# A change to a kernel

A Trainium2 kernel in raw Bass for eight cores. Each change is traced through the code before it is run; then its result is given, and at the end why.

## The inputs

From the reference program:

~~~python
kernel_name = 'mk_adaln_d1_jaxref_2048_075c8a'
~~~

The reference program's inputs, by name, type and shape, before any split over the cores:

~~~text
L0_attn_x: float32 [4, 2048, 2048]
L0_attn_wq: float32 [2048, 2048]
L0_attn_wk: float32 [2048, 2048]
L0_attn_wv: float32 [2048, 2048]
L0_attn_wo: float32 [2048, 2048]
L0_ffn_w1: float32 [8192, 2048]
L0_ffn_w2: float32 [8192, 2048]
L0_ffn_w3: float32 [2048, 8192]
L0_c: float32 [4, 2048]
L0_wmod: float32 [2048, 12288]
~~~

## The kernel

This version passes the check below. Parts that the changes do not touch are left out, as marked.

~~~python
import math
from contextlib import ExitStack
import numpy as np
import concourse.bass as bass
import concourse.mybir as mybir
from concourse.bass_utils import run_bass_kernel_spmd
F32 = mybir.dt.float32
BF16 = mybir.dt.bfloat16
AF = mybir.ActivationFunctionType
ALU = mybir.AluOpType
AX = mybir.AxisListType
B, T, D, NH, HD = 4, 2048, 2048, 16, 128
DFF = 8192
NKC = D // 128
NFC = DFF // 128
OWN = 1024
NTT = OWN // 128
SCALE_S = 1.0 / math.sqrt(HD)
MAGIC = 12582912.0
MODV = (2, 4, 3, 5)
TWO_PI = 2.0 * math.pi
CW1 = float(np.float32(TWO_PI))
CW2 = float(np.float32(np.float64(TWO_PI) - np.float64(np.float32(TWO_PI))))
CW3 = float(np.float64(TWO_PI) - np.float64(np.float32(TWO_PI)) - np.float64(CW2))
R2PI = float(np.float32(1.0 / TWO_PI))
PI_HALF = float(np.float32(math.pi / 2))
PI_HALF_LO = float(np.float64(math.pi / 2) - np.float64(np.float32(math.pi / 2)))
PI_F = float(np.float32(math.pi))
NU = NH * NTT
def unit_items(u):
    h, i = u // 8, u % 8
    if h < 12:
        g = h // 4 + 1
        p = [("K", h + 1, t) for t in range(4)] + [("Q", h + 1, t) for t in range(2)]
        p += [("V", g, 4 * (h % 4) + t) for t in range(4)]
        place = {0: (0, 1), 1: ("a", 2), 2: (3, "m0"), 3: ("a", 4),
                 4: (5, 6), 5: ("a", 7), 6: (8, "m1"), 7: ("a", 9)}[i]
    elif h < 15:
        p = [("K", h + 1, t) for t in range(4)] + [("Q", h + 1, t) for t in range(2)]
        place = {0: (0, None), 1: ("a", 1), 2: (2, "m0"), 3: ("a", None),
                 4: (3, None), 5: ("a", 4), 6: (5, "m1"), 7: ("a", None)}[i]
    else:
        p = []
        place = {0: (None, None), 1: ("a", None), 2: ("m0", None), 3: ("a", None),
                 4: (None, None), 5: ("a", None), 6: ("m1", None), 7: ("a", None)}[i]
    out = []
    for w in place:
        if w is None or (w == "a" and u < 3):
            out.append(None)
        elif w == "a":
            out.append(("AV", (u - 3) // 2, 0))
        elif w == "m0" or w == "m1":
            out.append(("M", 2 * h + (w == "m1"), 0))
        else:
            out.append(p[w])
    return out
ITEMS = []
for tg in range(4):
    ITEMS += [("V", 0, 4 * tg + t) for t in range(4)]
    ITEMS.append(("K", 0, tg))
    if tg < 2:
        ITEMS.append(("Q", 0, tg))
for u in range(NU):
    ITEMS += [it for it in unit_items(u) if it]
ITEMS.append(("AV", 63, 0))
INDEX = {it: n for n, it in enumerate(ITEMS)}
FREED = []
for n, it in enumerate(ITEMS):
    FREED.append(n // 2 + 1)
DONE = {it: n + 1 for it, n in INDEX.items()}
ROPE_ORDER = [n for n, it in enumerate(ITEMS) if it[0] in "KQ"]
ROPED = {ITEMS[n]: m for m, n in enumerate(ROPE_ORDER)}
PIECES = [("k", 0), ("q", 0)]
for h in range(NH):
    if h < 15:
        PIECES += [("k", h + 1), ("q", h + 1)]
    PIECES += [("m", 4 * h + j) for j in range(4)]
PIECE = {pc: n for n, pc in enumerate(PIECES)}
def piece_item(n):
    kind, i = PIECES[n]
    return {"k": ("K", i, 3), "q": ("Q", i, 1), "m": ("M", i // 2, 0)}[kind]
def piece_done(n):
    return DONE[piece_item(n)]
UNIT_OF = {it: u for u in range(NU) for it in unit_items(u) if it}
PIECES_AT = {u: [n for n in range(5, len(PIECES))
                 if UNIT_OF.get(piece_item(n - 5), -1) + 1 == u] for u in range(NU)}
NABS = 128
def build(nc):
    x_d = nc.dram_tensor("x", [T, D], F32, kind="ExternalInput").ap()
    cvec_d = nc.dram_tensor("cvec", [128, NKC], F32, kind="ExternalInput").ap()
    pos_d = nc.dram_tensor("pos", [1, T], F32, kind="ExternalInput").ap()
    wmc_d = nc.dram_tensor("wmc", [8, 128, NKC, 512], F32, kind="ExternalInput").ap()
    wmr_d = nc.dram_tensor("wmr", [D, 4 * D], F32, kind="ExternalInput").ap()
    wq_d = nc.dram_tensor("wq", [NH, 128, NKC, 128], F32, kind="ExternalInput").ap()
    wk_d = nc.dram_tensor("wk", [NH, 128, NKC, 128], F32, kind="ExternalInput").ap()
    wv_d = nc.dram_tensor("wv", [4, 128, NKC, 512], F32, kind="ExternalInput").ap()
    wo_d = nc.dram_tensor("wo", [4, 128, NKC, 512], F32, kind="ExternalInput").ap()
    w1_d = nc.dram_tensor("w1", [NFC, 128, NKC * 128], F32, kind="ExternalInput").ap()
    w2_d = nc.dram_tensor("w2", [NFC, 128, NKC * 128], F32, kind="ExternalInput").ap()
    w3_d = nc.dram_tensor("w3", [4 * 16, 128, 4 * 512], F32, kind="ExternalInput").ap()
    out_d = nc.dram_tensor("out", [OWN, D], F32, kind="ExternalOutput").ap()
    y_d = nc.dram_tensor("yspill", [NH, 128, OWN], BF16, kind="Internal").ap()
    x2_d = nc.dram_tensor("x2spill", [OWN, D], F32, kind="Internal").ap()
    row_d = nc.dram_tensor("modrow", [4, D], F32, kind="Internal").ap()
    eye_d = nc.inline_tensor(np.eye(128, dtype=np.float32), "eye").ap()
    r64 = np.arange(64, dtype=np.float32)
    fr = np.stack([r64, (r64 + 32) % 64, np.where(r64 < 32, 1.0, -1.0)], 1).astype(np.float32)
    fr_d = nc.inline_tensor(np.ascontiguousarray(fr), "frow").ap()
    base = (nc.sbuf_base + 31) & ~31
    def sb(name, shape, dtype, kb):
        return nc.alloc_sbuf_tensor_at(name, shape, dtype, offset=base + int(kb * 1024)).ap()
    idf = sb("idf", [128, 128], F32, 0)
    onf = sb("onf", [128, 128], F32, 0.5)
    idb = sb("idb", [128, 128], BF16, 1)
    smat = sb("smat", [128, NKC * 32], BF16, 1.25)
# ... lines 116 to 133 left out
    ksb = sb("ksb", [128, 2 * T], BF16, 69)
    qsb = sb("qsb", [128, 2 * OWN], BF16, 77)
    vsb = sb("vsb", [128, 2 * NKC * 512], BF16, 81)
    wvb = sb("wvb", [128, NKC * 512], BF16, 113)
    wrg = sb("wrg", [128, 5 * 2048], BF16, 129)
    pex = sb("pex", [128, 2 * 2048], BF16, 149)
    ptr = sb("ptr", [128, NKC * 512], BF16, 157)
    absr = sb("absr", [128, 4 * 1024], F32, 173)
    cosT = sb("cosT", [64, T], BF16, 189)
    sinT = sb("sinT", [64, T], BF16, 193)
# ... lines 144 to 155 left out
    rp = sb("rp", [64, 1024], F32, 93)
    ysb = sb("ysb", [128, NH * OWN], BF16, 5)
    wob = [sb("wo0", [128, NKC * 512], BF16, 113), sb("wo1", [128, NKC * 512], BF16, 81),
           sb("wo2", [128, NKC * 512], BF16, 37), sb("wo3", [128, NKC * 512], BF16, 53)]
    xres = sb("xres", [128, 2 * 2048], F32, 97)
# ... lines 161 to 165 left out
    sbb = sb("sbb", [128, 2048], F32, 173)
    hff = sb("hff", [128, NFC * OWN], BF16, 5)
    q12 = sb("q12", [128, NKC * OWN], BF16, 133)
    wld = sb("wld", [128, 4 * 1024], F32, 165)
    sqacc = sb("sqacc", [128, 1024], F32, 181)
# ... lines 171 to 183 left out
    PA = nc.alloc_psum_tensor("PA", [128, 2048], F32).ap()
    PB = nc.alloc_psum_tensor("PB", [128, 1024], F32).ap()
    PC = nc.alloc_psum_tensor("PC", [128, 1024], F32).ap()
    stack = ExitStack()
    def sem(name):
        return stack.enter_context(nc.semaphore(name))
    def sems(name, n):
        return [sem("%s%d" % (name, i)) for i in range(n)]
    ld_small, x_ld, mod_ld = sem("ld_small"), sems("x_ld", 4), sems("mod_ld", 4)
    wv_ld, wr_ld, abs_ld = sem("wv_ld"), sems("wr_ld", 5), sems("abs_ld", 4)
    wo_ld, row_st, y_st, y_ld = sems("wo_ld", 4), sem("row_st"), sems("y_st", 2), sem("y_ld")
    ga_ld, cs_ld, gb_ld = sem("ga_ld"), sem("cs_ld"), sem("gb_ld")
    xr_ld, x2_st = sems("xr_ld", 2), sems("x2_st", 2)
# ... lines 197 to 199 left out
    g_free = sems("g_free", 2)
    p_rot, p_kq, v_abs = sem("p_rot"), sem("p_kq"), sem("v_abs")
    v_max, v_bias, v_gate = sem("v_max"), sem("v_bias"), sem("v_gate")
    v_rec, v_norm, v_tc, v_row = sem("v_rec"), sem("v_norm"), sem("v_tc"), sem("v_row")
# ... lines 204 to 208 left out
    a_rope, a_silu, a_std, a_ln, a_exp = (
        sem("a_rope"), sem("a_silu"), sem("a_std"), sem("a_ln"), sem("a_exp"))
    a_abs, a_std2, a_h2, a_sq2 = sem("a_abs"), sem("a_std2"), sem("a_h2"), sem("a_sq2")
    a_rt, a_qm, a_q12, a_mg, a_su, a_sqh, a_bd = (
        sem("a_rt"), sem("a_qm"), sem("a_q12"), sem("a_mg"), sem("a_su"), sem("a_sqh"), sem("a_bd"))
    p_sb, p_sq, p_init = sem("p_sb"), sem("p_sq"), sem("p_init")
    pe_mod, pe_ln, pe_g, pe_s, pe_t = (
        sem("pe_mod"), sem("pe_ln"), sem("pe_g"), sem("pe_s"), sem("pe_t"))
    pe_ws, pe_wo, pe_qt, pe_du, pe_f, pe_bd = (
        sem("pe_ws"), sem("pe_wo"), sem("pe_qt"), sem("pe_du"), sem("pe_f"), sem("pe_bd"))
    pe_f2, pe_acc = sem("pe_f2"), sem("pe_acc")
    def part(t, i, n):
        return t[:, i * n:(i + 1) * n]
    G = [part(PC, 0, 512), part(PC, 1, 512)]
    TB = [part(PB, 0, 512).bitcast(BF16), part(PB, 1, 512).bitcast(BF16)]
    LNB = [part(PA, i, 512).bitcast(BF16) for i in range(4)] + TB
# ... lines 225 to 229 left out
    ACC = [part(PA, i, 512) for i in range(4)] + [part(PB, i, 512) for i in range(2)] + G
# ... lines 231 to 234 left out
    LAST_PROJ = DONE[("Q", 15, 1)]
    mxt, amx, ainv, s3, dd, ms, rs3, m3 = [part(tok8, i, 8) for i in range(8)]
    def freed_for(items):
        need = [0, 0]
        for it in items:
            n = INDEX[it]
            need[n % 2] = max(need[n % 2], FREED[n])
        return need
    def chunk(n):
        return flat[n // 128][(n % 128) * 131072:(n % 128 + 1) * 131072].rearrange(
            "(p n) -> p n", p=128)
    def ring_of(tau, hf):
        return 3 * tau + hf if tau < 128 else 384 + 2 * (tau - 128) + hf
    def sync_program(e):
        e.dma_start(out=cvec[:, 0:NKC], in_=cvec_d[:, :]).then_inc(ld_small, 16)
        e.dma_start(out=tab[:, 0:3], in_=fr_d[:, :]).then_inc(ld_small, 16)
        e.dma_start(out=idf[:, :], in_=eye_d[:, :]).then_inc(ld_small, 16)
        e.dma_start(out=rp[:, :],
                    in_=pos_d[0:1, 0:1024].broadcast_to((64, 1024))).then_inc(ld_small, 16)
        for t in range(4):
            e.dma_start(out=part(xrg, t, 2048),
                        in_=x_d[t * 128:(t + 1) * 128, :]).then_inc(x_ld[t], 16)
        e.wait_ge(v_rope, 12)
        e.dma_start(out=rp[:, :],
                    in_=pos_d[0:1, 1024:2048].broadcast_to((64, 1024))).then_inc(ld_small, 16)
        for t in range(4, 16):
            e.wait_ge(v_xh, t - 3)
            e.dma_start(out=part(xrg, t % 4, 2048),
                        in_=x_d[t * 128:(t + 1) * 128, :]).then_inc(x_ld[t % 4], 16)
        def load_abs(n):
            e.dma_start(out=part(absr, n % 4, 1024), in_=chunk(n)).then_inc(abs_ld[n % 4], 16)
        e.wait_ge(v_xh, 16)
        e.wait_ge(pe_ln, 32)
        for n in range(4):
            load_abs(n)
        for u in range(NU):
            for n in (2 * u + 4, 2 * u + 5):
                if n < 256:
                    e.wait_ge((a_abs, v_abs)[n % 2], (n - 4) // 2 + 1)
                    load_abs(n)
            p = (u - 4) // 2
            if u >= 4 and u % 2 == 0 and p < 60:
                n = INDEX[("AV", p, 0)]
                e.wait_ge(g_free[n % 2], FREED[n])
                e.dma_start(out=y_d[p // 4, :, (p % 4) * 256:(p % 4 + 1) * 256],
                            in_=part(yst, p % 2, 256)).then_inc(y_st[p % 2], 16)
            if u % 32 == 31:
                v = u // 32
                e.wait_ge(v_row, v + 1)
                for j in range(4):
                    e.dma_start(out=row_d[v:v + 1, j * 512:(j + 1) * 512],
                                in_=modacc[32 * j:32 * j + 1, :]).then_inc(row_st, 16)
            if u == 122:
                e.wait_ge(v_norm, 121)
                e.wait_ge(row_st, 64 * 3)
                e.dma_start(out=gab[:, :],
                            in_=row_d[0:1, :].broadcast_to((128, D))).then_inc(ga_ld, 16)
                e.wait_ge(pe_g, LAST_PROJ)
                e.wait_ge(y_st[0], 16 * 30)
                e.wait_ge(y_st[1], 16 * 30)
                e.dma_start(out=ysb[:, 0:15 * OWN].rearrange("p (h t) -> p h t", h=15),
                            in_=y_d[0:15, :, :].rearrange("h p t -> p h t")).then_inc(y_ld, 16)
        e.wait_ge(pe_g, DONE[("AV", 63, 0)])
        e.dma_start(out=part(xres, 0, 2048), in_=x_d[0:128, :]).then_inc(xr_ld[0], 16)
        e.wait_ge(a_abs, NABS)
        e.wait_ge(v_abs, NABS)
        e.dma_start(out=cbb[:, :], in_=row_d[1:2, :].broadcast_to((128, D))).then_inc(cs_ld, 16)
        e.dma_start(out=sbb[:, :], in_=row_d[2:3, :].broadcast_to((128, D))).then_inc(cs_ld, 16)
        e.dma_start(out=part(xres, 1, 2048), in_=x_d[128:256, :]).then_inc(xr_ld[1], 16)
        for tt in range(NTT):
            e.wait_ge(v_x2, 2 * tt + 2)
            e.dma_start(out=x2_d[tt * 128:(tt + 1) * 128, :],
                        in_=part(xres, tt % 2, 2048)).then_inc(x2_st[tt % 2], 16)
            if tt + 2 < NTT:
                e.wait_ge(x2_st[tt % 2], 16 * (tt // 2 + 1))
                e.wait_ge(a_h2, tt + 1)
                e.dma_start(out=part(xres, tt % 2, 2048),
                            in_=x_d[(tt + 2) * 128:(tt + 3) * 128, :]).then_inc(xr_ld[tt % 2], 16)
        def slot_free(n):
            m = n - 4
            if m < 0:
                e.wait_ge(v_cb, 8)
                e.wait_ge(p_sb, 8)
            elif m < 384 and m % 3 == 2:
                e.wait_ge(a_abs, NABS + m // 3 + 1)
            elif m < 384:
                e.wait_ge(v_t, 2 * (m // 3) + m % 3 + 1)
            else:
                e.wait_ge(v_t, 256 + m - 384 + 1)
        def load_tile(tau):
            src = (w1_d, w2_d)[tau % 2][tau // 2] if tau < 128 else w3_d[tau - 128]
            for hf in range(2):
                n = ring_of(tau, hf)
                slot_free(n)
                e.dma_start(out=part(wld, n % 4, 1024),
                            in_=part(src, hf, 1024)).then_inc(w_ld[n % 4], 16)
            if tau < 128:
                n = 3 * tau + 2
                slot_free(n)
                e.dma_start(out=part(wld, n % 4, 1024),
                            in_=chunk(256 + tau)).then_inc(w_ld[n % 4], 16)
# ... lines 336 to 340 left out
        def load_x2(m):
            dgq, tt = m // 8, m % 8
            e.dma_start(out=xo[tt][:, :],
                        in_=x2_d[tt * 128:(tt + 1) * 128, dgq * 512:(dgq + 1) * 512]).then_inc(
                x2_ld[tt], 16)
        def store_out(m):
            dgq, tt = m // 8, m % 8
            e.wait_ge(v_out, m + 1)
            e.dma_start(out=out_d[tt * 128:(tt + 1) * 128, dgq * 512:(dgq + 1) * 512],
                        in_=xo[tt][:, :]).then_inc(out_st[tt], 16)
        for j in range(64):
            load_tile(128 + j)
            if j == 4:
# ... lines 354 to 356 left out
                for m in range(8):
                    load_x2(m)
            if j % 16 == 4 and j > 16:
                for tt in range(8):
                    store_out(8 * (j // 16 - 1) + tt)
                for tt in range(8):
                    e.wait_ge(out_st[tt], 16 * (j // 16))
                    load_x2(8 * (j // 16) + tt)
        for tt in range(8):
            store_out(24 + tt)
        for tt in range(8):
            e.wait_ge(out_st[tt], 16 * 4)
    def gpsimd_program(e):
        for m in range(8):
            if m >= 4:
                e.wait_ge(pe_mod, m - 3)
            e.dma_start(out=part(mring, m % 4, NKC * 512),
                        in_=wmc_d[m].rearrange("p k n -> p (k n)")).then_inc(mod_ld[m % 4], 16)
        def load_piece(n):
            kind, i = PIECES[n]
            if n >= 5:
                e.wait_ge(pe_g, piece_done(n - 5))
            if kind == "m":
                v, kc = MODV[i // 16] - 2, i % 16
                src = wmr_d[kc * 128:(kc + 1) * 128, v * D:(v + 1) * D]
            else:
                src = (wk_d if kind == "k" else wq_d)[i].rearrange("p k n -> p (k n)")
            e.dma_start(out=part(wrg, n % 5, 2048), in_=src).then_inc(wr_ld[n % 5], 16)
        def load_wv(g):
            if g:
                e.wait_ge(pe_g, DONE[("V", g - 1, 15)])
            e.dma_start(out=wvb[:, :], in_=wv_d[g].rearrange("p k n -> p (k n)")).then_inc(wv_ld, 16)
        def load_wo(c):
            e.dma_start(out=wob[c][:, :],
                        in_=wo_d[c].rearrange("p k n -> p (k n)")).then_inc(wo_ld[c], 16)
        def rotate(kind, h, t):
            n = INDEX[(kind, h, t)]
            m = ROPED[(kind, h, t)]
            src = raw[m % 2]
            cs = slice(t * 512, (t + 1) * 512)
            dst = part(ksb, h % 2, T) if kind == "K" else part(qsb, h % 2, OWN)
            e.wait_ge(g_free[n % 2], FREED[n])
            if m:
                e.wait_ge(p_kq, m)
            e.tensor_tensor(out=rt2[0:32, :], in0=src[32:64, :], in1=sinT[32:64, cs],
                            op=ALU.mult).then_inc(p_rot)
            e.tensor_tensor(out=rt2[32:64, :], in0=src[0:32, :], in1=sinT[0:32, cs],
                            op=ALU.mult).then_inc(p_rot)
            e.wait_ge(p_rot, 3 * m + 2)
            e.tensor_tensor(out=src[0:64, :], in0=src[0:64, :], in1=cosT[:, cs],
                            op=ALU.mult).then_inc(p_rot)
            e.tensor_copy(out=dst[64:128, cs], in_=src[64:128, :])
            e.wait_ge(p_rot, 3 * m + 3)
            e.tensor_tensor(out=dst[0:64, cs], in0=src[0:64, :], in1=rt2[:, :],
                            op=ALU.add).then_inc(p_kq)
        load_wv(0)
        for n in range(5):
            load_piece(n)
        for tg in range(4):
            rotate("K", 0, tg)
            if tg < 2:
                rotate("Q", 0, tg)
        for u in range(NU):
            h = u // 8
            if u % 32 == 0 and h < 12:
                load_wv(h // 4 + 1)
            for n in PIECES_AT[u]:
                load_piece(n)
            if u == 104:
                e.wait_ge(pe_g, DONE[("AV", 47, 0)])
                load_wo(0)
                load_wo(1)
            for it in unit_items(u):
                if it and it[0] in "KQ":
                    rotate(*it)
        e.wait_ge(pe_g, LAST_PROJ)
        load_wo(2)
        load_wo(3)
        e.wait_ge(cs_ld, 32)
        for tt in range(NTT):
            e.wait_ge(v_cb, tt + 1)
            e.tensor_tensor(out=h2b[tt % 2][:, :], in0=h2b[tt % 2][:, :], in1=sbb[:, :],
                            op=ALU.add).then_inc(p_sb)
        e.wait_ge(v_q, NTT)
        e.memset(sqacc[:, :], 0.0).then_inc(p_init)
        e.wait_ge(p_init, 1)
        for f in range(NFC):
            e.wait_ge(a_sqh, f + 1)
            if f:
                e.wait_ge(p_sq, f)
            e.tensor_tensor(out=sqacc[:, :], in0=sqacc[:, :], in1=ubuf[:, :],
                            op=ALU.add).then_inc(p_sq)
    def vector_program(e):
        e.memset(cst[:, 0:1], 1e-5)
        e.memset(cst[:, 1:2], 1e-6)
        e.memset(cst[:, 2:3], MAGIC)
        e.memset(tab[:, 3:4], 10000.0)
        e.memset(onf[:, :], 1.0).then_inc(v_const)
        hl2 = hl.rearrange("p (k t) -> p k t", t=2)
        e.wait_ge(a_silu, 1)
        e.tensor_copy(out=hl2[:, :, 0], in_=cvec[:, NKC:2 * NKC]).then_inc(v_hl)
        e.wait_ge(v_hl, 1)
        e.tensor_tensor(out=hl2[:, :, 1], in0=cvec[:, NKC:2 * NKC], in1=hl2[:, :, 0],
                        op=ALU.subtract).then_inc(v_hl)
        e.tensor_copy(out=smat.rearrange("p (k t) -> p k t", t=32),
                      in_=hl2[:, :, 0:1].broadcast_to((128, NKC, 32))).then_inc(v_hl)
# ... lines 463 to 465 left out
        for q in range(4):
# ... lines 467 to 488 left out
            if tb == 0:
                e.tensor_scalar_add(out=rr[:, :], in0=rr[:, :], scalar1=PI_HALF).then_inc(v_rope)
                e.wait_ge(v_rope, n + 7)
                e.tensor_scalar_add(out=rr[:, :], in0=rr[:, :], scalar1=PI_HALF_LO).then_inc(v_rope)
            else:
                e.tensor_scalar(out=ra[:, :], in0=rr[:, :], scalar1=-PI_F, scalar2=CW1,
                                op0=ALU.is_lt, op1=ALU.mult).then_inc(v_rope)
# ... lines 496 to 505 left out
        def ln_evict(m):
            tg, kp = m // 8, m % 8
            e.wait_ge(pe_ln, m + 1)
            for kc in (2 * kp, 2 * kp + 1):
                e.tensor_scalar(out=h_sb[:, kc * T + tg * 512:kc * T + (tg + 1) * 512],
                                in0=part(LNB[m % 6], kc % 2, 512), scalar1=modc[:, kc:kc + 1],
                                scalar2=modc[:, 16 + kc:17 + kc], op0=ALU.mult,
                                op1=ALU.add).then_inc(v_ln)
# ... lines 514 to 551 left out
        def add_row(i):
            n, v = INDEX[("M", i, 0)], i // 8
            e.wait_ge(pe_g, n + 1)
            if i % 8 == 0:
                if v:
# ... lines 557 to 563 left out
            if i % 8 == 7:
                e.wait_ge(g_free[n % 2], FREED[n])
                if v == 0 or v == 3:
                    ng = 4 if v else 0
                    e.tensor_scalar(out=modt[:, :], in0=modacc[:, :], scalar1=0.0, scalar2=2.0,
                                    op0=ALU.is_ge, op1=ALU.mult).then_inc(v_gate)
# ... lines 570 to 576 left out
                                        scalar1=0.25).then_inc(v_gate)
                    e.wait_ge(v_gate, ng + 4)
                    e.tensor_tensor(out=modacc[:, :], in0=modacc[:, :], in1=modt[:, :],
                                    op=ALU.mult).then_inc(v_row)
                else:
                    e.tensor_scalar_add(out=modacc[:, :], in0=modacc[:, :],
                                        scalar1=1.0 if v == 1 else 0.0).then_inc(v_row)
        def unit_evict(it):
            if it and it[0] == "M":
                add_row(it[1])
        def copy_t(u):
            for hf in range(2):
                e.wait_ge(pe_t, 2 * u + hf + 1)
                e.tensor_copy(out=ptr4[:, 8 * hf:8 * hf + 8, u % 4 * 128:(u % 4 + 1) * 128],
                              in_=TB[hf].rearrange("p (k s) -> p k s", k=8)).then_inc(v_tc)
        def abs_sum(n):
            e.wait_ge(abs_ld[n % 4], 16 * (n // 4 + 1))
            e.tensor_reduce(out=accw[:, n:n + 1], in_=part(absr, n % 4, 1024), axis=AX.X,
                            op=ALU.add, apply_absolute_value=True).then_inc(v_abs)
        for u in range(NU):
            e.wait_ge(pe_s, u + 1)
            e.tensor_reduce(out=nm[:, u % 4:u % 4 + 1], in_=PA[:, :], axis=AX.X, op=ALU.max,
                            negate=True).then_inc(v_max)
            e.wait_ge(v_max, u + 1)
            e.tensor_scalar_mul(out=nm[:, 4 + u % 4:5 + u % 4], in0=nm[:, u % 4:u % 4 + 1],
                                scalar1=SCALE_S).then_inc(v_bias)
            if u:
                unit_evict(unit_items(u - 1)[1])
            abs_sum(2 * u + 1)
            e.wait_ge(a_exp, u + 1)
            e.reciprocal(out=lsum[:, 4 + u % 4:5 + u % 4],
                         in_=lsum[:, u % 4:u % 4 + 1]).then_inc(v_rec)
            e.wait_ge(v_rec, u + 1)
            e.tensor_scalar_mul(out=part(pex, u % 2, 2048), in0=part(pex, u % 2, 2048),
                                scalar1=lsum[:, 4 + u % 4:5 + u % 4]).then_inc(v_norm)
            if u:
                copy_t(u - 1)
            unit_evict(unit_items(u)[0])
        copy_t(NU - 1)
        e.wait_ge(a_abs, NABS)
        e.wait_ge(v_abs, NABS)
        e.tensor_reduce(out=wss[:, 0:2], in_=accw[:, 0:256].rearrange("p (w n) -> p w n", w=2),
                        axis=AX.X, op=ALU.add).then_inc(v_ws)
        def residual(tt):
            xt = part(xres, tt % 2, 2048)
            e.wait_ge(xr_ld[tt % 2], 16 * (tt // 2 + 1))
            for c in range(2):
                e.wait_ge(pe_wo, 4 * tt + 2 * c + 2)
                if tt or c:
                    e.wait_ge(v_x2, 2 * tt + c)
                e.tensor_tensor(out=atmp[:, :], in0=part(PA, c, 1024), in1=part(gab, c, 1024),
                                op=ALU.mult).then_inc(v_ev)
                e.wait_ge(v_ev, 2 * tt + c + 1)
                e.tensor_tensor(out=part(xt, c, 1024), in0=part(xt, c, 1024), in1=atmp[:, :],
                                op=ALU.add).then_inc(v_x2)
            e.wait_ge(v_x2, 2 * tt + 2)
            if tt:
                e.wait_ge(v_ag2, tt)
            for c in range(4):
                i = e.bn_stats(out=st[:, c * 6:(c + 1) * 6], in_=part(xt, c, 512))
            i.then_inc(v_bn2)
            e.wait_ge(v_bn2, tt + 1)
            e.bn_aggr(out=mv[:, 0:2], in_=st[:, :]).then_inc(v_ag2)
        def token_scale(tt):
            n = 6 * tt
            e.wait_ge(p_sb, tt + 1)
            e.tensor_reduce(out=tk[:, 1:2], in_=h2b[tt % 2][:, :], axis=AX.X, op=ALU.max,
                            apply_absolute_value=True).then_inc(v_mx2)
            if tt == 0:
# ... lines 646 to 665 left out
        def quantise(tt):
            e.wait_ge(a_qm, tt + 1)
            e.tensor_scalar_add(out=qtb[tt % 2][:, :], in0=h2b[tt % 2][:, :],
                                scalar1=-MAGIC).then_inc(v_q)
            e.wait_ge(v_tk, 6 * tt + 4)
            if tt:
                e.wait_ge(pe_du, tt)
            e.tensor_scalar_mul(out=dg1[:, :], in0=idf[:, :],
                                scalar1=d1c[:, tt:tt + 1]).then_inc(v_dg)
        def put_du(tt):
            e.wait_ge(pe_du, tt + 1)
            e.tensor_copy(out=part(du1, tt, 128), in_=G[1][:, 0:128]).then_inc(v_du)
# ... lines 678 to 702 left out
        def make_tern(tau):
            if 3 <= tau < 131:
                e.wait_ge(pe_f, 2 * (tau - 3) + 2)
            elif tau >= 131 and tau % 16 == 2:
                e.wait_ge(pe_acc, 8 * ((tau - 131) // 16 + 1))
            elif tau >= 131:
                e.wait_ge(pe_f2, 15 * ((tau - 131) // 16) + (tau - 131) % 16 + 1)
            tn = part(tern, tau % 3, 2048)
# ... lines 711 to 717 left out
        def gate_mult(f):
            e.wait_ge(pe_f, 4 * f + 4)
            e.wait_ge(a_su, f + 1)
            e.tensor_tensor(out=part(hff, f, OWN), in0=ubuf[:, :], in1=U2[f % 2],
                            op=ALU.mult).then_inc(v_h)
            e.wait_ge(v_h, f + 1)
            if f:
                e.wait_ge(v_mx, 2 * f)
                e.tensor_tensor(out=mxb[:, :], in0=mxb[:, :], in1=part(hff, f, OWN),
                                op=ALU.max).then_inc(v_mx)
            else:
                e.tensor_copy(out=mxb[:, :], in_=part(hff, 0, OWN)).then_inc(v_mx)
            e.wait_ge(v_mx, 2 * f + 1)
            e.scalar_tensor_tensor(out=mxb[:, :], in0=part(hff, f, OWN), scalar=-1.0,
                                   in1=mxb[:, :], op0=ALU.mult, op1=ALU.max).then_inc(v_mx)
        make_tern(0)
        make_tern(1)
        e.wait_ge(v_du, NTT)
        for f in range(NFC):
            if f:
                gate_mult(f - 1)
            if f == NFC - 1:
                e.wait_ge(a_abs, NABS + 128)
                e.tensor_reduce(out=wss[:, 2:3], in_=accw[:, 256:384], axis=AX.X,
                                op=ALU.add).then_inc(v_ws)
# ... lines 743 to 774 left out
        def quant3(k3):
            e.tensor_tensor(out=part(qt3, k3 % 2, 1024), in0=part(hff, k3, OWN), in1=sbc[:, :],
                            op=ALU.mult).then_inc(v_qt)
            e.wait_ge(v_qt, k3 + 1)
            e.tensor_scalar(out=part(hff, k3, OWN), in0=part(qt3, k3 % 2, 1024), scalar1=MAGIC,
                            scalar2=MAGIC, op0=ALU.add, op1=ALU.subtract).then_inc(v_q3)
        def out_scale():
            e.tensor_tensor(out=dd, in0=d2c[:, :], in1=d2c[:, :], op=ALU.mult).then_inc(v_bd)
            e.wait_ge(pe_bd, 3)
            e.wait_ge(v_bd, 8)
            e.scalar_tensor_tensor(out=ms, in0=PB[:, 0:8], scalar=1.0 / DFF, in1=dd, op0=ALU.mult,
                                   op1=ALU.mult).then_inc(v_bd)
        def out_scale2():
            e.wait_ge(a_bd, 1)
            e.reciprocal(out=rs3, in_=ms).then_inc(v_bd)
            e.wait_ge(v_bd, 10)
            e.tensor_tensor(out=m3, in0=mxt, in1=rs3, op=ALU.mult).then_inc(v_bd)
            e.wait_ge(v_bd, 11)
            e.tensor_scalar(out=m3, in0=m3, scalar1=1e-5, scalar2=1.0 / 127.0, op0=ALU.max,
                            op1=ALU.mult).then_inc(v_bd)
            e.wait_ge(v_bd, 12)
            e.tensor_scalar_mul(out=m3, in0=m3, scalar1=wsm[:, 2:3]).then_inc(v_bd)
            e.wait_ge(v_bd, 13)
            e.wait_ge(gb_ld, 16)
        def finish(m):
            dgq, tt = m // 8, m % 8
            e.wait_ge(pe_acc, m + 1)
            e.scalar_tensor_tensor(out=part(etmp, m % 2, 512), in0=ACC[tt], scalar=m3[:, tt:tt + 1],
                                   in1=part(gbb, dgq, 512), op0=ALU.mult,
                                   op1=ALU.mult).then_inc(v_acc)
            e.wait_ge(x2_ld[tt], 16 * (dgq + 1))
            e.wait_ge(v_acc, m + 1)
            e.tensor_tensor(out=xo[tt][:, :], in0=xo[tt][:, :], in1=part(etmp, m % 2, 512),
                            op=ALU.add).then_inc(v_out)
# ... lines 809 to 821 left out
    def scalar_program(e):
# ... lines 823 to 840 left out
        def ln_std(t):
            e.wait_ge(v_ag, t + 1)
            e.activation(out=mv[:, 2:3], in_=mv[:, 1:2], func=AF.Sqrt,
                         bias=cst[:, 0:1]).then_inc(a_std)
        def ln_evict(m):
            tg, kp = m // 8, m % 8
            e.wait_ge(pe_ln, m + 1)
            for kc in (2 * kp, 2 * kp + 1):
                e.activation(out=h_sb[:, kc * T + tg * 512:kc * T + (tg + 1) * 512],
                             in_=part(LNB[m % 6], kc % 2, 512), func=AF.Identity,
                             scale=modc[:, kc:kc + 1], bias=modc[:, 16 + kc:17 + kc]).then_inc(a_ln)
        def evict(it):
            if it is None or it[0] == "M":
                return
            n = INDEX[it]
            ps = G[n % 2]
            e.wait_ge(pe_g, n + 1)
            if it[0] in "KQ":
                m = ROPED[it]
                if m >= 2:
                    e.wait_ge(p_kq, m - 1)
                e.activation(out=raw[m % 2][:, :], in_=ps[:, :],
                             func=AF.Identity).then_inc(g_free[n % 2])
            elif it[0] == "V":
                _, g, t = it
                e.activation(out=part(part(vsb, g % 2, NKC * 512), t, 512), in_=ps[:, :],
                             func=AF.Identity).then_inc(g_free[n % 2])
            else:
                p = it[1]
                if p < 60:
                    if p >= 2:
                        e.wait_ge(y_st[p % 2], 16 * (p // 2))
                    dst = part(yst, p % 2, 256)
                else:
                    dst = part(part(ysb, 15, OWN), p - 60, 256)
                e.activation(out=dst, in_=ps[:, 0:256], func=AF.Identity).then_inc(g_free[n % 2])
        for t in range(4):
            ln_std(t)
        e.wait_ge(v_ca, 2)
        for kp in range(0, 8, 2):
            ln_evict(kp)
        for tg in range(4):
            for t in range(4):
                evict(("V", 0, 4 * tg + t))
                if tg < 3:
                    ln_std(4 * tg + 4 + t)
            if tg < 3:
                for kp in range(0, 8, 2):
                    ln_evict(8 * tg + 8 + kp)
            evict(("K", 0, tg))
            if tg < 2:
                evict(("Q", 0, tg))
        def abs_sum(n, buf, ld, cnt):
            e.wait_ge(ld, cnt)
            e.activation(out=buf, in_=buf, func=AF.Abs, accum_out=accw[:, n:n + 1]).then_inc(a_abs)
        for u in range(NU):
            if u:
                evict(unit_items(u - 1)[1])
            e.wait_ge(v_bias, u + 1)
            if u >= 2:
                e.wait_ge(pe_t, 2 * u - 2)
            e.activation(out=part(pex, u % 2, 2048), in_=PA[:, :], func=AF.Exp,
                         bias=nm[:, 4 + u % 4:5 + u % 4], scale=SCALE_S,
                         accum_out=lsum[:, u % 4:u % 4 + 1]).then_inc(a_exp)
            evict(unit_items(u)[0])
            n = 2 * u
            abs_sum(n, part(absr, n % 4, 1024), abs_ld[n % 4], 16 * (n // 4 + 1))
        evict(("AV", 63, 0))
        def norm2(tt):
            e.wait_ge(v_rs2, 2 * tt + 2)
            if tt >= 2:
                e.wait_ge(v_q, tt - 1)
            e.activation(out=h2b[tt % 2][:, :], in_=part(xres, tt % 2, 2048), func=AF.Identity,
                         scale=mv[:, 3:4], bias=tk[:, 0:1]).then_inc(a_h2)
        def square2(tt):
            e.wait_ge(p_sb, tt + 1)
            if tt >= 2:
                e.wait_ge(pe_qt, 2 * tt - 2)
            e.activation(out=qtb[tt % 2][:, :], in_=h2b[tt % 2][:, :], func=AF.Square,
                         accum_out=tk[:, 7:8]).then_inc(a_sq2)
            e.wait_ge(a_sq2, tt + 1)
            e.activation(out=tk[:, 2:3], in_=tk[:, 7:8], func=AF.Sqrt, scale=1.0 / D,
                         bias=cst[:, 1:2]).then_inc(a_rt)
        def scale2(tt):
            e.wait_ge(v_tk, 6 * tt + 6)
            e.activation(out=h2b[tt % 2][:, :], in_=h2b[tt % 2][:, :], func=AF.Identity,
                         scale=tk[:, 6:7], bias=cst[:, 2:3]).then_inc(a_qm)
        def copy_q(tt):
            for hf in range(2):
                e.wait_ge(pe_qt, 2 * tt + hf + 1)
                e.activation(out=q123[:, 8 * hf:8 * hf + 8, tt * 128:(tt + 1) * 128],
                             in_=TB[hf].rearrange("p (k s) -> p k s", k=8),
                             func=AF.Identity).then_inc(a_q12)
        for tt in range(NTT + 1):
            if tt:
# ... lines 936 to 947 left out
        def round_w(tau):
            col = tau % 2 if tau < 128 else 2
            if tau == 0:
                e.wait_ge(v_ws, 3)
            elif tau == 128:
                e.wait_ge(v_ws, 6)
            for hf in range(2):
# ... lines 955 to 959 left out
            if tau < 128:
                n = 3 * tau + 2
                abs_sum(256 + tau, part(wld, n % 4, 1024), w_ld[n % 4], 16 * (n // 4 + 1))
        def square_h(f):
            e.wait_ge(v_h, f + 1)
            e.activation(out=ubuf[:, :], in_=part(hff, f, OWN), func=AF.Square).then_inc(a_sqh)
        round_w(0)
        round_w(1)
# ... lines 968 to 981 left out
    def tensor_program(e):
# ... lines 983 to 1007 left out
        def bank_wait(n):
            if n >= 2:
                e.wait_ge(g_free[n % 2], FREED[n - 2])
        def project(kind, h, t):
            n = INDEX[(kind, h, t)]
            bank_wait(n)
            if kind == "V":
                if t == 0:
                    e.wait_ge(wv_ld, 16 * (h + 1))
                for kc in range(NKC):
                    i = e.matmul(G[n % 2], h_sb[:, kc * T + t * 128:kc * T + (t + 1) * 128],
                                 part(wvb, kc, 512), start=(kc == 0), stop=(kc == NKC - 1))
            else:
                pc = PIECE[(kind.lower(), h)]
                if t == 0:
                    e.wait_ge(wr_ld[pc % 5], 16 * (pc // 5 + 1))
                for kc in range(NKC):
                    i = e.matmul(G[n % 2], part(part(wrg, pc % 5, 2048), kc, 128),
                                 h_sb[:, kc * T + t * 512:kc * T + (t + 1) * 512],
                                 start=(kc == 0), stop=(kc == NKC - 1))
            i.then_inc(pe_g)
        def weigh_values(p):
            n, h = INDEX[("AV", p, 0)], p // 4
# ... lines 1031 to 1036 left out
            for kk in range(NKC):
                i = e.matmul(G[n % 2][:, 0:256],
                             vs[:, kk * 512 + (h % 4) * 128:kk * 512 + (h % 4 + 1) * 128],
                             ptr[:, kk * 512 + (p % 2) * 256:kk * 512 + (p % 2 + 1) * 256],
                             start=(kk == 0), stop=(kk == NKC - 1))
            i.then_inc(pe_g)
        def mod_rows(i):
            n = INDEX[("M", i, 0)]
            bank_wait(n)
            for r in range(2):
                pc = PIECE[("m", 2 * i + r)]
                kc = (2 * i + r) % 16
                e.wait_ge(wr_ld[pc % 5], 16 * (pc // 5 + 1))
                for j in range(4):
                    ins = e.matmul(G[n % 2][32 * j:32 * j + 32, :], part(smat, kc, 32),
                                   part(part(wrg, pc % 5, 2048), j, 512),
                                   start=(r == 0), stop=(r == 1))
            ins.then_inc(pe_g)
        def item(it):
            if it is None:
                return
            if it[0] == "AV":
                weigh_values(it[1])
            elif it[0] == "M":
                mod_rows(it[1])
            else:
                project(*it)
        def scores(u):
            h, i = u // 8, u % 8
            if i == 0:
                e.wait_ge(p_kq, 6 * (h + 1))
            if u:
                e.wait_ge(a_exp, u)
            for kb in range(4):
                ins = e.matmul(part(PA, kb, 512), part(part(qsb, h % 2, OWN), i, 128),
                               part(part(ksb, h % 2, T), kb, 512), start=True, stop=True)
            ins.then_inc(pe_s)
        def transpose_p(u):
            e.wait_ge(v_norm, u + 1)
            for hf in range(2):
                if u:
                    e.wait_ge(v_tc, 2 * u - 1 + hf)
                for j in range(8):
                    i = e.matmul(part(TB[hf], j, 128), part(part(pex, u % 2, 2048), 8 * hf + j, 128),
                                 idb[:, :], is_transpose=True)
                i.then_inc(pe_t)
        ln_transpose(0)
        for tg in range(4):
            e.wait_ge(a_ln, 8 * tg + 8)
            e.wait_ge(v_ln, 8 * tg + 8)
            for t in range(4):
                project("V", 0, 4 * tg + t)
            if tg < 3:
                ln_transpose(tg + 1)
            project("K", 0, tg)
            if tg < 2:
                project("Q", 0, tg)
        for u in range(NU):
            scores(u)
            item(unit_items(u)[0])
            if u:
                transpose_p(u - 1)
            item(unit_items(u)[1])
        transpose_p(NU - 1)
        weigh_values(63)
        def transpose_q(tt):
            e.wait_ge(v_q, tt + 1)
            for hf in range(2):
                if tt:
                    e.wait_ge(a_q12, 2 * tt - 1 + hf)
                for j in range(8):
                    i = e.matmul(part(TB[hf], j, 128), part(qtb[tt % 2], 8 * hf + j, 128),
                                 idb[:, :], is_transpose=True)
                i.then_inc(pe_qt)
            e.wait_ge(v_dg, tt + 1)
            if tt:
                e.wait_ge(v_du, tt)
            e.matmul(G[1][:, 0:128], onf[:, :], dg1[:, :], start=True, stop=True).then_inc(pe_du)
        e.wait_ge(y_ld, 16)
        for b, cnt in enumerate(freed_for([("AV", p, 0) for p in range(60, 64)])):
            e.wait_ge(g_free[b], cnt)
        e.wait_ge(a_exp, NU)
        for tt in range(NTT):
            for c in range(4):
                if tt == 0:
                    e.wait_ge(wo_ld[c], 16)
                else:
                    e.wait_ge(v_ev, 2 * tt - 1 + c // 2)
                for kc in range(NKC):
                    i = e.matmul(part(PA, c, 512),
                                 ysb[:, kc * OWN + tt * 128:kc * OWN + (tt + 1) * 128],
                                 part(wob[c], kc, 512), start=(kc == 0), stop=(kc == NKC - 1))
                i.then_inc(pe_wo)
                if tt == 0 and c == 1:
                    e.wait_ge(v_ws, 1)
                    e.matmul(G[0][:, 0:2], onf[:, :], wss[:, 0:2], start=True,
                             stop=True).then_inc(pe_ws)
                if tt >= 2 and c == 1:
                    transpose_q(tt - 2)
        transpose_q(NTT - 2)
        transpose_q(NTT - 1)
        e.wait_ge(a_q12, 16)
        e.wait_ge(v_ev, 16)
        e.wait_ge(v_du, NTT)
        for f in range(NFC):
            for w, us in enumerate((U1, U2)):
                e.wait_ge(v_tern, 2 * f + w + 1)
                if f >= 2:
                    e.wait_ge((v_u1, v_h)[w], f - 1)
                tn = part(tern, (2 * f + w) % 3, 2048)
                for th in range(2):
                    for kc in range(NKC):
                        i = e.matmul(part(us[f % 2], th, 512), part(tn, kc, 128),
                                     q12[:, kc * OWN + th * 512:kc * OWN + (th + 1) * 512],
                                     start=(kc == 0), stop=(kc == NKC - 1))
                    i.then_inc(pe_f)
                if f == NFC - 1 and w == 0:
                    e.wait_ge(v_h, NFC - 1)
                    e.wait_ge(v_ws, 4)
# ... lines 1156 to 1172 left out
        for j in range(64):
# ... lines 1174 to 1178 left out
            for tt in range(8):
                if g == 0 and dgq:
                    e.wait_ge(v_acc, 8 * (dgq - 1) + tt + 1)
                for k in range(4):
                    k3 = 4 * g + k
                    i = e.matmul(ACC[tt], hff[:, k3 * OWN + tt * 128:k3 * OWN + (tt + 1) * 128],
                                 part(tn, k, 512), start=(k3 == 0), stop=(k3 == NFC - 1))
                if g == 15:
# ... lines 1187 to 1196 left out
def _host_prep(inputs, b, half):
    x = np.asarray(inputs["L0_attn_x"][b])
    own = half * OWN
    pos = (np.arange(T) + own) % T
    c = np.asarray(inputs["L0_c"][b])
    return {"x": np.ascontiguousarray(x[pos]).astype(np.float32),
            "cvec": np.ascontiguousarray(c.reshape(NKC, 128).T).astype(np.float32),
            "pos": pos.astype(np.float32).reshape(1, T)}
def _til(w, no, ni):
    return np.ascontiguousarray(
        np.asarray(w).reshape(no // 128, 128, ni // 128, 128).transpose(0, 3, 2, 1)
    ).astype(np.float32)
def _wide(w):
    return np.ascontiguousarray(
        np.asarray(w).T.reshape(NKC, 128, 4, 512).transpose(2, 1, 0, 3)).astype(np.float32)
# ... lines 1212 to 1229 left out
def kernel(**inputs):
# ... lines 1231 to 1241 left out
    for core in range(8):
        b, half = core // 2, core % 2
        own = half * OWN
        out[b, own:own + OWN, :] = res.results[core]["out"]
    return out
~~~

## The check

Each version is built for the chip and then run in the instruction-level simulator with its race detector on. The run must end, and the outputs must be finite and agree with the reference within bounds. A version can fail by a data race, a semaphore race, a deadlock, NaN or inf, wrong values, a read of memory that it has not written, or a refusal by the build. The simulator fills memory that was never written with NaN and refuses most reads of bytes that still belong to an earlier tile. The race detector takes semaphore waits and drains, with what follows from them, as order. Queue order serves between TensorE's matmuls and transposes, except in the row-tile case below; on another engine it does not order a compute instruction's write after an earlier compute instruction's read, whatever the distance. It also counts as data races, when nothing orders them, two engines on one PSUM bank and 32-partition quadrant, reads included; two matmuls from different row tiles of one tiling mode into one bank and quadrant; and two Pool instructions in which different Q7 cores both read or both write the same 16 partitions, the cores being counted from each operand's start partition. A wait on an engine's compute instruction covers its earlier compute instructions. Most reads of SBUF or PSUM bytes last written under another tensor's name are refused, padding included.

## Change 1, to the kernel above

~~~diff
--- before.py
+++ after.py
@@ -33,16 +33,16 @@
         g = h // 4 + 1
         p = [("K", h + 1, t) for t in range(4)] + [("Q", h + 1, t) for t in range(2)]
         p += [("V", g, 4 * (h % 4) + t) for t in range(4)]
-        place = {0: (0, 1), 1: ("a", 2), 2: (3, "m0"), 3: ("a", 4),
-                 4: (5, 6), 5: ("a", 7), 6: (8, "m1"), 7: ("a", 9)}[i]
+        place = {0: (0, 1), 1: (2, "a"), 2: (3, "m0"), 3: (4, "a"),
+                 4: (5, 6), 5: (7, "a"), 6: (8, "m1"), 7: (9, "a")}[i]
     elif h < 15:
         p = [("K", h + 1, t) for t in range(4)] + [("Q", h + 1, t) for t in range(2)]
-        place = {0: (0, None), 1: ("a", 1), 2: (2, "m0"), 3: ("a", None),
-                 4: (3, None), 5: ("a", 4), 6: (5, "m1"), 7: ("a", None)}[i]
+        place = {0: (0, None), 1: (1, "a"), 2: (2, "m0"), 3: (None, "a"),
+                 4: (3, None), 5: (4, "a"), 6: (5, "m1"), 7: (None, "a")}[i]
     else:
         p = []
-        place = {0: (None, None), 1: ("a", None), 2: ("m0", None), 3: ("a", None),
-                 4: (None, None), 5: ("a", None), 6: ("m1", None), 7: ("a", None)}[i]
+        place = {0: (None, None), 1: (None, "a"), 2: ("m0", None), 3: (None, "a"),
+                 4: (None, None), 5: (None, "a"), 6: ("m1", None), 7: (None, "a")}[i]
     out = []
     for w in place:
         if w is None or (w == "a" and u < 3):
@@ -84,7 +84,11 @@
 UNIT_OF = {it: u for u in range(NU) for it in unit_items(u) if it}
 PIECES_AT = {u: [n for n in range(5, len(PIECES))
                  if UNIT_OF.get(piece_item(n - 5), -1) + 1 == u] for u in range(NU)}
-NABS = 128
+ABS_AT = [range(9 * u // 4, min(256, 9 * (u + 1) // 4)) for u in range(NU)]
+ON_DVE = [n % 9 in (1, 4, 7) for n in range(256)]
+ABS_CNT = [sum(1 for m in range(n + 1) if ON_DVE[m] == ON_DVE[n]) for n in range(256)]
+NABS_D = sum(ON_DVE)
+NABS = 256 - NABS_D
 def build(nc):
     x_d = nc.dram_tensor("x", [T, D], F32, kind="ExternalInput").ap()
     cvec_d = nc.dram_tensor("cvec", [128, NKC], F32, kind="ExternalInput").ap()
@@ -268,10 +272,10 @@
         for n in range(4):
             load_abs(n)
         for u in range(NU):
-            for n in (2 * u + 4, 2 * u + 5):
-                if n < 256:
-                    e.wait_ge((a_abs, v_abs)[n % 2], (n - 4) // 2 + 1)
-                    load_abs(n)
+            for n in ABS_AT[u]:
+                if n + 4 < 256:
+                    e.wait_ge(v_abs if ON_DVE[n] else a_abs, ABS_CNT[n])
+                    load_abs(n + 4)
             p = (u - 4) // 2
             if u >= 4 and u % 2 == 0 and p < 60:
                 n = INDEX[("AV", p, 0)]
@@ -289,15 +293,17 @@
                 e.wait_ge(row_st, 64 * 3)
                 e.dma_start(out=gab[:, :],
                             in_=row_d[0:1, :].broadcast_to((128, D))).then_inc(ga_ld, 16)
+            if u in (118, 120, 124):
+                h0, h1 = {118: (0, 7), 120: (7, 14), 124: (14, 15)}[u]
                 e.wait_ge(pe_g, LAST_PROJ)
-                e.wait_ge(y_st[0], 16 * 30)
-                e.wait_ge(y_st[1], 16 * 30)
-                e.dma_start(out=ysb[:, 0:15 * OWN].rearrange("p (h t) -> p h t", h=15),
-                            in_=y_d[0:15, :, :].rearrange("h p t -> p h t")).then_inc(y_ld, 16)
+                e.wait_ge(y_st[0], 32 * h1)
+                e.wait_ge(y_st[1], 32 * h1)
+                e.dma_start(out=ysb[:, h0 * OWN:h1 * OWN].rearrange("p (h t) -> p h t", h=h1 - h0),
+                            in_=y_d[h0:h1, :, :].rearrange("h p t -> p h t")).then_inc(y_ld, 16)
         e.wait_ge(pe_g, DONE[("AV", 63, 0)])
         e.dma_start(out=part(xres, 0, 2048), in_=x_d[0:128, :]).then_inc(xr_ld[0], 16)
         e.wait_ge(a_abs, NABS)
-        e.wait_ge(v_abs, NABS)
+        e.wait_ge(v_abs, NABS_D)
         e.dma_start(out=cbb[:, :], in_=row_d[1:2, :].broadcast_to((128, D))).then_inc(cs_ld, 16)
         e.dma_start(out=sbb[:, :], in_=row_d[2:3, :].broadcast_to((128, D))).then_inc(cs_ld, 16)
         e.dma_start(out=part(xres, 1, 2048), in_=x_d[128:256, :]).then_inc(xr_ld[1], 16)
@@ -386,9 +392,10 @@
             if g:
                 e.wait_ge(pe_g, DONE[("V", g - 1, 15)])
             e.dma_start(out=wvb[:, :], in_=wv_d[g].rearrange("p k n -> p (k n)")).then_inc(wv_ld, 16)
-        def load_wo(c):
-            e.dma_start(out=wob[c][:, :],
-                        in_=wo_d[c].rearrange("p k n -> p (k n)")).then_inc(wo_ld[c], 16)
+        def load_wo(c, q):
+            e.dma_start(out=part(wob[c], q, 2048),
+                        in_=wo_d[c][:, 4 * q:4 * q + 4, :].rearrange("p k n -> p (k n)")).then_inc(
+                wo_ld[c], 16)
         def rotate(kind, h, t):
             n = INDEX[(kind, h, t)]
             m = ROPED[(kind, h, t)]
@@ -422,16 +429,15 @@
                 load_wv(h // 4 + 1)
             for n in PIECES_AT[u]:
                 load_piece(n)
-            if u == 104:
+            if 98 <= u < 114 and u % 2 == 0:
                 e.wait_ge(pe_g, DONE[("AV", 47, 0)])
-                load_wo(0)
-                load_wo(1)
+                load_wo((u - 98) // 8, (u - 98) // 2 % 4)
+            elif 118 <= u < 126:
+                e.wait_ge(pe_g, LAST_PROJ)
+                load_wo(2 + (u - 118) // 4, (u - 118) % 4)
             for it in unit_items(u):
                 if it and it[0] in "KQ":
                     rotate(*it)
-        e.wait_ge(pe_g, LAST_PROJ)
-        load_wo(2)
-        load_wo(3)
         e.wait_ge(cs_ld, 32)
         for tt in range(NTT):
             e.wait_ge(v_cb, tt + 1)
@@ -602,7 +608,9 @@
                                 scalar1=SCALE_S).then_inc(v_bias)
             if u:
                 unit_evict(unit_items(u - 1)[1])
-            abs_sum(2 * u + 1)
+            for n in ABS_AT[u]:
+                if ON_DVE[n]:
+                    abs_sum(n)
             e.wait_ge(a_exp, u + 1)
             e.reciprocal(out=lsum[:, 4 + u % 4:5 + u % 4],
                          in_=lsum[:, u % 4:u % 4 + 1]).then_inc(v_rec)
@@ -614,7 +622,7 @@
             unit_evict(unit_items(u)[0])
         copy_t(NU - 1)
         e.wait_ge(a_abs, NABS)
-        e.wait_ge(v_abs, NABS)
+        e.wait_ge(v_abs, NABS_D)
         e.tensor_reduce(out=wss[:, 0:2], in_=accw[:, 0:256].rearrange("p (w n) -> p w n", w=2),
                         axis=AX.X, op=ALU.add).then_inc(v_ws)
         def residual(tt):
@@ -903,8 +911,9 @@
                          bias=nm[:, 4 + u % 4:5 + u % 4], scale=SCALE_S,
                          accum_out=lsum[:, u % 4:u % 4 + 1]).then_inc(a_exp)
             evict(unit_items(u)[0])
-            n = 2 * u
-            abs_sum(n, part(absr, n % 4, 1024), abs_ld[n % 4], 16 * (n // 4 + 1))
+            for n in ABS_AT[u]:
+                if not ON_DVE[n]:
+                    abs_sum(n, part(absr, n % 4, 1024), abs_ld[n % 4], 16 * (n // 4 + 1))
         evict(("AV", 63, 0))
         def norm2(tt):
             e.wait_ge(v_rs2, 2 * tt + 2)
@@ -1112,14 +1121,14 @@
             if tt:
                 e.wait_ge(v_du, tt)
             e.matmul(G[1][:, 0:128], onf[:, :], dg1[:, :], start=True, stop=True).then_inc(pe_du)
-        e.wait_ge(y_ld, 16)
+        e.wait_ge(y_ld, 48)
         for b, cnt in enumerate(freed_for([("AV", p, 0) for p in range(60, 64)])):
             e.wait_ge(g_free[b], cnt)
         e.wait_ge(a_exp, NU)
         for tt in range(NTT):
             for c in range(4):
                 if tt == 0:
-                    e.wait_ge(wo_ld[c], 16)
+                    e.wait_ge(wo_ld[c], 64)
                 else:
                     e.wait_ge(v_ev, 2 * tt - 1 + c // 2)
                 for kc in range(NKC):
~~~

### Trace

1. The diff, hunk by hunk.
 - `place`: in odd units "a" (the AV item) moves from slot 0 to slot 1. `ITEMS`, `INDEX`, `FREED`, `DONE` and the G bank parities follow.
 - `ABS_AT`, `ON_DVE`, `ABS_CNT`, `NABS_D`, `NABS`: a new split of the 256 abs chunks, touching `a_abs`, `v_abs`, `abs_ld` and `absr`.
 - Sync: `load_abs(n + 4)` per `ABS_AT`. The `ysb` load becomes three DMAs at u = 118, 120, 124, on `y_st` and `y_ld`.
 - Pool: `load_wo(c, q)` in quarters, on `wob` and `wo_ld`, spread over u = 98..112 and 118..125.
 - Vector and scalar: abs loops over `ABS_AT[u]`, with vector's end wait on `NABS_D`.
 - Tensor: waits `y_ld` 48 and `wo_ld` 64.

2. Abs split, counts. 256 = 28·9 + 4, so `NABS_D` = 84 + 1 = 85 and `NABS` = 171. `ABS_AT[0]` = {0,1}, `ABS_AT[1]` = {2,3}, `ABS_AT[3]` = {6,7,8}, `ABS_AT[113]` = {254,255}, and empty from 114. Each chunk appears once. `slot_free` and the final ACT wait use `NABS + m // 3 + 1` and `NABS + 128`, and these start from 171 as well.

3. Abs ring. Could a slot be overwritten while the other engine reads it? Chunk 4 (DVE) reuses the slot of chunk 0 (ACT). Sync waits `a_abs` ≥ `ABS_CNT[0]` = 1 before `load_abs(4)`, and DVE waits `abs_ld[0]` ≥ 32. In a middle trip, chunk 103 (103 % 9 = 4) is on DVE, and chunk 107 loads only after its count. Each `abs_ld` increment follows the previous reader's wait, so no wait can be met by a stray increment. A unit holds at most 3 chunks, so chunk n−4 lies in an earlier unit and sync does not need the same unit to finish first.

4. AV moved behind `transpose_p(u - 1)`. Can `ptr` be overwritten early? AV p runs in unit 2p+3 and reads quarters 2p%4 and (2p+1)%4. The transpose now in front is that of unit 2p+2, copied to another quarter. The next writer of quarter 2p%4 is `copy_t(2p+4)`, which waits `pe_t` from PE unit 2p+5, behind AV p. TensorE matmuls complete in program order as the Trainium skill's TensorE page states, so that wait covers AV p. The wait at the head of `weigh_values` is left out; later placement only makes its operands older.

5. Banks. Slot 1 of unit u waits at most on slot 1 of unit u−1, which scalar evicts at the start of unit u, or vector does in `unit_evict(unit_items(u - 1)[1])`. Slot 0 waits on items evicted in unit u−1 or earlier. K, Q, V and M keep their units, so `PIECES_AT` and the rope order are unchanged. No stall arises in the middle of the loop.

6. Y stores. AV p is in unit 2p+3 slot 1, so scalar evicts it at the start of unit 2p+4, where sync stores it after `g_free[n % 2]`. Evicting p waits `y_st` ≥ 16·(p//2), and store p−2 was issued in sync unit 2p. This holds for p = 2 and p = 59 (unit 121, stored at 122).

7. `ysb` loads. At u = 118, h1 = 7: `y_st` ≥ 224 is 14 stores per parity, p = 0..27. At 120: 448 is 28 stores, p ≤ 55. At 124: 480 is 30 stores, p ≤ 59, all issued by 122. `LAST_PROJ` is Q(15,1) in PE unit 118 slot 0. All abs work ended at unit 113, so sync blocking there starves nobody. The three DMAs sum to 48.

8. `load_wo`. At u = 98 Pool waits for AV 47, PE unit 97. V(3,15) is in unit 95, so `wvb` is free for wo0. The g = 2 half of `vsb` at 81 is last read by AV 47, so wo1 is free. Quarters q = 0..3 for c = 0 run at u = 98, 100, 102, 104, and for c = 1 at 106..112. At 118..125, c = 2 and 3 wait for `LAST_PROJ`. Does PE unit 118 slot 0 need Pool's unit 118 rotate? Its bank wait concerns an earlier item, whose eviction asks only for `p_kq` from earlier rotates. The block is not circular. Each `wo_ld[c]` totals 64.

9. The loop's end under the new placement. `unit_items(127)`: h = 15, i = 7, place `(None, "a")`, giving (None, AV 62). Before, it was (AV 62, None). Who evicts AV 62? Scalar's loop has `if u: evict(unit_items(u - 1)[1])` at the top and `evict(unit_items(u)[0])` later. In the last trip, u = 127, these evict `unit_items(126)[1]` = None and `unit_items(127)[0]` = None. After the loop stands only `evict(("AV", 63, 0))`. Slot 1 of unit 127 would be reached only by a trip u = 128, which `range(NU)` does not have. The diff adds no eviction there.

10. Could vector evict it? `unit_evict` handles only `it[0] == "M"`, and its loop has the same reach. AV 62 thus has no reader and no `g_free` increment.

11. Consequence. The list ends: M 31 (unit 126 slot 0), AV 62, AV 63, at indices L−3, L−2, L−1. AV 62's bank differs from that of M 31 and AV 63. PE issues AV 63; the bank check inside `weigh_values` is left out, but by the `bank_wait` rule it needs M 31's release, which arrives. Scalar then evicts AV 63. PE next runs `for b, cnt in enumerate(freed_for([("AV", p, 0) for p in range(60, 64)])): e.wait_ge(g_free[b], cnt)`. For AV 62's bank, `cnt` = `FREED[L-2]`, one increment for every item in that bank including AV 62. Only `FREED[L-2] - 1` items were released, and no later printed item increments `g_free` before PE proceeds.

12. Does anything rescue that wait? Vector goes on to `residual(0)`, which waits `pe_wo` ≥ 2; scalar's norm work follows from it, and sync waits `v_x2`. All of these depend on PE's output projection, which is behind the stuck wait. Nothing breaks the circle.

13. Weighing. Abs rings, `ptr` reuse, `y_st` counts and `wo` loads all close on printed lines, so no earlier fault is found. The missing eviction of AV 62 is certain on every schedule, and PE is expected to stop at the `g_free` wait before the output projection. Even without that wait, head 15 of `ysb` would lack 256 columns, but the hang is met first. The forecast is a deadlock.

Verdict before the run: it deadlocks (chance of passing: 3 in 100).

### Result

The version deadlocked.

~~~text
DeadlockException: Deadlock detected!
simulate(): machine quiescent with 5 timeline(s) still parked — deadlock:
  Core 0: PE is stuck at I-19383 (EventSemaphore, just after kernel.py:1047): g_free0 (Sem163) is 127 and must be >= 128. Everything found on this core that adds to it has run; DVE I-5498 (TensorTensor, kernel.py:568) is the last in program order.
  Core 0: DVE is stuck at I-5581 (EventSemaphore, just before kernel.py:635): pe_wo (Sem222) is 0 and must be >= 2. PE I-19402 (Matmult, kernel.py:1135) would add 1, but comes 19 instructions after I-19383, where PE is stuck; 31 more instructions would add to it.
  Core 0: ACT is stuck at I-9805 (EventSemaphore, just before kernel.py:948): v_ag2 (Sem179) is 0 and must be >= 1. DVE I-5596 (BNStatsAggregate, kernel.py:647) would add 1, but comes 15 instructions after I-5581, where DVE is stuck; 7 more instructions would add to it.
  Core 0: SP is stuck at I-834 (EventSemaphore, just before kernel.py:312): v_x2 (Sem177) is 0 and must be >= 2. DVE I-5584 (TensorTensor, kernel.py:638) would add 1, but comes 3 instructions after I-5581, where DVE is stuck; 15 more instructions would add to it.
  Core 0: PL is stuck at I-3134 (EventSemaphore, just before kernel.py:444): v_cb (Sem181) is 0 and must be >= 1. DVE I-5603 (TensorTensor, kernel.py:706) would add 1, but comes 22 instructions after I-5581, where DVE is stuck; 7 more instructions would add to it.
~~~

## Trying a fix

Steps 9 to 11 found it: PE I-19383 needs `g_free0` 128, which is `FREED[254]` for AV 62, but no engine evicts slot 1 of unit 127, so it stays at 127. Scalar must evict it after the loop, before AV 63.

~~~diff
--- before.py
+++ after.py
@@ -915,4 +915,5 @@
                 if not ON_DVE[n]:
                     abs_sum(n, part(absr, n % 4, 1024), abs_ld[n % 4], 16 * (n // 4 + 1))
+        evict(unit_items(NU - 1)[1])
         evict(("AV", 63, 0))
         def norm2(tt):
~~~

The added call waits for AV 62's matmuls, copies them into head 15 of `ysb` and raises `g_free0` to 128. AV 63 uses the other bank and, for that bank, needs only the release of M 31, so no circle forms. The placement of AV behind the transpose stays. The remaining risk is a race or a later fault in the phases that the deadlock hid, such as the new `wo_ld`, `y_ld` and abs counts, all of which close on printed lines. Chance of passing: 92 in 100.

The patched version passed the check.

The pass confirms that the added eviction closes the hang and hides no later fault; the patched version was not run on a chip. It cures the fault and gives up nothing of the change. Putting only unit 127 back to `("a", None)` should also release AV 62, in the last trip; that was not run. The forecast is wrong to call the `y_ld` and first abs counts hidden: `e.wait_ge(y_ld, 48)` and vector's waits on `NABS` and `NABS_D` had passed before the park.

## Why change 1 failed

The deciding rule comes from the code: every item needs one release of its bank, because `FREED` counts them all. Before the change, AV 62 stood in slot 0 and `evict(unit_items(u)[0])` released it inside the last trip. A chip would hang too (not run), since the Trainium skill's page on debugging hangs names unsatisfiable semaphore waits as a cause.

The trace in hindsight. The forecast was right. Step 9 decided it by running the last trip by hand and finding that no trip 128 exists; steps 10 to 12 carried it to the `g_free` wait. Step 11 left the count as `FREED[L-2]`, which is 128 with 256 items. Steps 4 and 11 touched the left-out head of `weigh_values`; the message settles the doubt in step 11, since PE had passed AV 63 when it parked. The patched version keeps the abs split, the `ptr` order, the three `ysb` loads and the `wo_ld` quarters, so the checker accepts those together.

To carry over. When work moves to a slot whose eviction runs one loop trip later, trace the last trip and confirm that code after the loop evicts what that trip leaves in the slot. Compare the total of releases with the final wait on each bank.
